# A change to a kernel

A Trainium2 kernel in Tile for eight cores. Each change is traced through the code before it is run; then its result is given, and at the end why.

## The inputs

From the reference program:

~~~python
kernel_name = 'mk_hybrid_d1_jaxref_r8_1bcb6a'
~~~

The reference program's inputs, by name, type and shape, before any split over the cores:

~~~text
L0_attn_a_hidden_states: bfloat16 [4, 512, 256]
L0_attn_a_Wq: bfloat16 [256, 256]
L0_attn_a_bq: bfloat16 [256]
L0_attn_a_Wk: bfloat16 [256, 256]
L0_attn_a_bk: bfloat16 [256]
L0_attn_a_Wv: bfloat16 [256, 256]
L0_attn_a_bv: bfloat16 [256]
L0_attn_a_Wo: bfloat16 [256, 256]
L0_attn_a_bo: bfloat16 [256]
L0_attn_a_latent_keys: bfloat16 [64, 256]
L0_attn_b_Wq: bfloat16 [256, 256]
L0_attn_b_Wk: bfloat16 [256, 256]
L0_attn_b_Wv: bfloat16 [256, 256]
L0_attn_b_Wo: bfloat16 [256, 256]
L0_attn_b_Wg1: bfloat16 [8, 256]
L0_attn_b_Wg2: bfloat16 [256, 8]
L0_attn_b_o_norm_weight: bfloat16 [8]
L0_ffn_Wsh_up: bfloat16 [2, 256, 128]
L0_ffn_Wsh_down: bfloat16 [2, 128, 256]
L0_ffn_Wrt_up: bfloat16 [16, 256, 128]
L0_ffn_Wrt_down: bfloat16 [16, 128, 256]
L0_ffn_W_router: bfloat16 [256, 16]
~~~

## The kernel

This version passes the check below. Lines that stand in the diff are not repeated here, as marked.

~~~python
import math
import numpy as np
import ml_dtypes
import concourse.bass as bass
from concourse import mybir
from concourse.replica_groups import get_cc_xor_peer_info
F32 = mybir.dt.float32
BF16 = mybir.dt.bfloat16
F16 = mybir.dt.float16
ALU = mybir.AluOpType
ACTF = mybir.ActivationFunctionType
AX = mybir.AxisListType
BIG = 1e30
MASK16 = 60000.0
N_EXP = 16
PTW = 768
OFF_A, OFF_B = 64, 576
Q_LO = (0, 64, 128, 192)
def input_shard_spec():
# ... lines 20 to 49 stand in the diff
    tri = np.where(np.arange(64)[None, :] >= (r % 64)[:, None], 3.0e38, 0.0)
    ind = (r[:, None] // 32 == np.arange(4)[None, :]) / 32.0
    m8 = (r[:, None] // 16 == np.arange(8)[None, :]) * 1.0
    m16 = (r[:, None] // 8 == np.arange(16)[None, :]) * 1.0
    kc = np.zeros((128, 4, 24), np.float32)
    for b in range(4):
        kc[r, b, 4 * b + r // 32] = -MASK16
        kc[:, b, 16] = 256.0
    e0 = np.zeros((128, 128), np.float32)
    e0[0] = 1.0
    rsc = np.where((r % 32 >= 8) & (r % 32 < 24), MASK16, 1.0).astype(np.float32)[:, None]
    t16 = np.concatenate([ident, ind, kc.reshape(128, 96), e0], 1).astype(np.float16)
    tb = np.concatenate([ident, tri, m8, m16], 1).astype(ml_dtypes.bfloat16)
    return t16, tb, rsc
def kernel(tc, ins, outs):
    from contextlib import ExitStack
    nc = tc.nc
    with ExitStack() as es:
        _body(tc, nc, ins, outs[0], es)
def _body(tc, nc, ins, out, es):
    V, S, G, T = nc.vector, nc.scalar, nc.gpsimd, nc.tensor
    W = {k.replace("L0_", ""): v for k, v in ins.items()}
    cpool = es.enter_context(tc.sbuf_pool(name="const", bufs=1))
    wpool = es.enter_context(tc.sbuf_pool(name="work", bufs=2))
    spool = es.enter_context(tc.sbuf_pool(name="small", bufs=4))
# ... lines 75 to 80 stand in the diff
        return psum.tile(shape, dt, tag="ps", name=name)
    prep_n = [0]
    def ps2(shape, dt=F32, name="psp"):
        prep_n[0] ^= 1
        return pacc.tile(shape, dt, tag=f"acc{prep_n[0]}", name=name)
    xown = ct([128, 2, 256], F16, name="xown")
    xpar = ct([128, 2, 256], F16, name="xpar")
    xkv = ct([128, 2, 4, 2, 64], F16, name="xkv")
    gath = ct([128, 2, 8, 256], name="gath")
    par = nc.sync.snap(nc.sync.partition_id() % 2)
    xin = ct([128, 2, 256], name="xin")
    xsrc = W["attn_a_hidden_states"][0].rearrange("(t i q s) d -> q t i s d", t=2, i=4, q=2, s=32)
    for t in range(2):
        nc.sync.dma_start(
            out=xin[:, t, :],
# ... lines 96 to 109 stand in the diff
    kconst = t16[:, 132:228].rearrange("p (b c) -> p b c", b=4)
    e0 = t16[:, 228:356]
    def load2(name, eng):
        t = ct([128, 2, 256], name="w_" + name)
        eng.dma_start(out=t[:], in_=W[name].rearrange("(t p) f -> p t f", p=128))
        return t
    nc.scalar.dma_start(out=tb[:], in_=tb_d[:])
    nc.scalar.dma_start(out=lat[:], in_=W["attn_a_latent_keys"][:, :])
    wq_a = load2("attn_a_Wq", nc.scalar)
    nc.scalar.dma_start(out=t16[:], in_=t16_d[:])
# ... lines 120 to 126 stand in the diff
    wr = ct([128, 2, 16], name="wr")
    nc.sync.dma_start(out=wr[:], in_=W["ffn_W_router"].rearrange("(p k) e -> p k e", k=2))
    wup = ct([128, 18, 2, 128], name="wup")
    wdn = ct([128, 18, 256], name="wdn")
    nc.sync.dma_start(out=wup[:, 0:2], in_=W["ffn_Wsh_up"].rearrange("e (p k) d -> p e k d", k=2))
    nc.sync.dma_start(out=wdn[:, 0:2], in_=W["ffn_Wsh_down"].rearrange("e p h -> p e h"))
    wq_b = load2("attn_b_Wq", nc.sync)
    wk_b = load2("attn_b_Wk", nc.sync)
    wv_b = load2("attn_b_Wv", nc.sync)
    wo_b = load2("attn_b_Wo", nc.sync)
    wg1 = ct([8, 256], name="wg1")
    nc.sync.dma_start(out=wg1[:], in_=W["attn_b_Wg1"][:, :])
    wg2 = ct([128, 2, 8], name="wg2")
    nc.sync.dma_start(out=wg2[:], in_=W["attn_b_Wg2"].rearrange("(t p) r -> p t r", p=128))
    for q in range(2):
        sl = slice(8 * q, 8 * q + 8)
# ... lines 143 to 187 stand in the diff
    latT = ct([128, 2, 64], name="latT")
# ... lines 189 to 195 stand in the diff
            op=ALU.mult,
# ... lines 197 to 238 stand in the diff
            T.matmul(pcm[:, k], lhsT=kslice(wv_a[:, j], k), rhs=woTa[:, j], start=(j == 0), stop=(j == 1))
    S.copy(out=cmat[:], in_=pcm[:])
# ... lines 241 to 346 stand in the diff
            pb = ps([128, 2, 256])
            for u in range(2):
                T.matmul(pb[:, u], lhsT=sel[:, 2 * i + u - 2], rhs=gT[:], start=True, stop=True)
            mid2 = cpool.tile([128, 2, 256], BF16, tag=f"mid2_{i}", name=f"mid2_{i}")
            V.tensor_tensor(out=mid2[:], in0=mids[i][:], in1=pb[:], op=ALU.mult)
            mids[i] = mid2
        def down(i, t):
# ... lines 354 to 384 stand in the diff
        inc0 = bin(peer.peer_dma_mask).count("1")
        cc.remote_dma(
            xpar[:].rearrange("p k t -> p (k t)"), xown[:].rearrange("p k t -> p (k t)"),
            remote_sem=cc.sems[0], pid=peer.peer_pid, routing_id=peer.peer_routing_id, dma_engine_mask=peer.peer_dma_mask,
        )
    cc.wait_inc(cc.sems[0], inc0, acquire=[xpar[:]])
# ... lines 391 to 476 stand in the diff
        sa = {(v, u): ps([128, 448], name="sa") for v in range(2) for u in range(2)}
        sb = [ps([128, 2, 192], name="sb") for u in range(2)]
        def mm(dst, v, u, k0, q0):
            T.matmul(dst, lhsT=KT[rr[u], g + v, k0:k0 + 128], rhs=QT[rr[u], g + v, q0:256], start=True, stop=True)
        for v in range(2):
            for u in range(2):
                mm(sa[v, u][:, 192:448], v, u, 0, 0)
            for u in range(2):
                mm(sa[v, u][:, 0:192], v, u, 128, 64)
            for u in range(2):
                S.activation(PT[:, 4 * (g + v) + j + u, 64:512], sa[v, u][:], ACTF.Exp)
        for v in range(2):
            for u in range(2):
                mm(sb[u][:, v, 64:192], v, u, 256, 128)
            for u in range(2):
                mm(sb[u][:, v, 0:64], v, u, 384, 192)
        for u in range(2):
            h0 = 4 * g + j + u
            hs = slice(h0, h0 + 5, 4)
            S.activation(PT[:, hs, 576:768], sb[u][:], ACTF.Exp)
            w1 = PT[0:64, hs, 64:448].rearrange("p h (a c) -> p h a c", a=2)[:, :, :, 0:64]
            w2 = PT[0:64, hs, 576:704].rearrange("p h (a c) -> p h a c", a=2)
            for w in (w1, w2):
                V.tensor_tensor(
                    out=w, in0=w, in1=tri[0:64].unsqueeze(1).unsqueeze(1).to_broadcast([64, 2, 2, 64]), op=ALU.min
                )
    def pv(p):
        g, j = 2 * (p // 2), 2 * (p % 2)
        for h in (4 * g + j, 4 * g + j + 1, 4 * g + j + 4, 4 * g + j + 5):
            for t, o, b, st, sp in (
                (0, 0, 1, True, False), (0, 256, 0, False, True),
                (1, 128, 1, True, False), (1, 384, 0, False, False), (1, 512, 3, False, False), (1, 640, 2, False, True),
            ):
# ... lines 510 to 551 stand in the diff
        for arm in tc.SwitchCoreId([mybir.EngineType.Pool], n=256):
            me = arm.logical % 8
            if me:
                peer = get_cc_xor_peer_info(arm.logical, me, node_id_4=arm.node_id_4)
                cc.remote_dma(
                    gath[:, t, me], x4[:, t],
                    remote_sem=cc.sems[1 + t], pid=peer.peer_pid, routing_id=peer.peer_routing_id,
                    dma_engine_mask=peer.peer_dma_mask,
                )
            else:
                n = 0
                for r in range(1, 8):
# ... lines 564 to 570 stand in the diff
        for r in range(1, 8):
            (nc.sync if r % 2 else nc.scalar).dma_start(out=ov[r // 2, r % 2, t], in_=gath[:, t, r])
~~~

## The check

Each version is built for the chip and then run in the instruction-level simulator with its race detector on. The run must end, and the outputs must be finite and agree with the reference within bounds. A version can fail by a data race, a semaphore race, a deadlock, NaN or inf, wrong values, a read of memory that it has not written, or a refusal by the build. The simulator fills memory that was never written with NaN and refuses most reads of bytes that still belong to an earlier tile. Tile gives a tile its slot at its first write; tiles of one tag take their slots in the order in which the code first writes them, while other ready work may be reordered; a deadlock over slots is found when the kernel is built.

## Change 1, to the kernel above

~~~diff
--- before.py
+++ after.py
@@ -20,30 +20,26 @@
     return {"L0_attn_a_hidden_states": (("core_a", "core_b"), None, None)}
 def _parity_tables():
     inv = 1.0 / 10000.0 ** (np.arange(0, 8, 2, dtype=np.float32) / np.float32(8))
-    out = np.zeros((2, 128, 128), np.float32)
+    fut = np.zeros((2, 128, 32), np.float32)
+    rot = np.zeros((2, 128, 6, 16), np.float32)
     r = np.arange(128)
+    def cs(chunk):
+        pos = (chunk * 32 + r % 32).astype(np.float32)
+        f = pos[:, None] * inv[None, :].astype(np.float32)
+        c, s = np.cos(f), np.sin(f)
+        return np.concatenate([c, c, -s, s], 1)
     for p in range(2):
         for t in range(2):
             chunk = 2 * (4 * t + r // 32) + p
-            pos = (chunk * 32 + r % 32).astype(np.float32)
-            f = pos[:, None] * inv[None, :].astype(np.float32)
-            c, s = np.cos(f), np.sin(f)
-            sc = np.float32(1.0 / math.sqrt(8))
-            out[p, :, 32 + t * 8:32 + t * 8 + 8] = np.concatenate([c, c], 1) * sc
-            out[p, :, 48 + t * 8:48 + t * 8 + 8] = np.concatenate([-s, s], 1) * sc
+            rot[p, :, t] = cs(chunk) * np.float32(1.0 / math.sqrt(8))
             for n in range(16):
                 b, w = n // 4, n % 4
                 kc = 2 * (2 * b + w % 2) + (p if w < 2 else 1 - p)
-                out[p, :, t * 16 + n] = np.where(kc == chunk, BIG, np.where(kc > chunk, -BIG, 0.0))
+                fut[p, :, t * 16 + n] = np.where(kc == chunk, BIG, np.where(kc > chunk, -BIG, 0.0))
         for b in range(4):
             w = r // 32
-            kc = 2 * (2 * b + w % 2) + np.where(w < 2, p, 1 - p)
-            pos = (kc * 32 + r % 32).astype(np.float32)
-            f = pos[:, None] * inv[None, :].astype(np.float32)
-            c, s = np.cos(f), np.sin(f)
-            out[p, :, 64 + b * 8:64 + b * 8 + 8] = np.concatenate([c, c], 1)
-            out[p, :, 96 + b * 8:96 + b * 8 + 8] = np.concatenate([-s, s], 1)
-    return out
+            rot[p, :, 2 + b] = cs(2 * (2 * b + w % 2) + np.where(w < 2, p, 1 - p))
+    return fut, rot.reshape(2, 128, 96).astype(np.float16)
 def _const_tables():
     r = np.arange(128)
     ident = np.eye(128, dtype=np.float32)
@@ -75,6 +71,7 @@
     mpool = es.enter_context(tc.sbuf_pool(name="mid", bufs=4))
     psum = es.enter_context(tc.psum_pool(name="psum", bufs=6))
     pacc = es.enter_context(tc.psum_pool(name="pacc", bufs=1))
+    ET = mybir.EngineType
     def ct(shape, dt=BF16, name=None):
         return cpool.tile(shape, dt, name=name)
     def ps(shape, dt=F32, name="ps"):
@@ -96,14 +93,17 @@
             in_=xsrc[bass.ds(par, 1), t].rearrange("q i s d -> (q i) s d"),
         )
     t16_np, tb_np, rsc_np = _const_tables()
+    fut_np, rot_np = _parity_tables()
     tb_d = nc.inline_tensor(tb_np, name="const_bf16")
     t16_d = nc.inline_tensor(t16_np, name="const_f16")
     rsc_d = nc.inline_tensor(rsc_np, name="const_f32")
-    ptab_d = nc.inline_tensor(_parity_tables(), name="parity_tables")
+    fut_d = nc.inline_tensor(fut_np, name="future_tables")
+    rot_d = nc.inline_tensor(rot_np, name="rope_tables")
     tb = ct([128, tb_np.shape[1]], name="tb")
     t16 = ct([128, t16_np.shape[1]], F16, name="t16")
     rsc = ct([128, 1], F32, name="rsc")
-    ptab = ct([128, 128], F32, name="ptab")
+    fut = ct([128, 32], F32, name="fut")
+    rot = ct([128, 96], F16, name="rot")
     lat = ct([64, 256], name="lat")
     ident, tri, m8, m16 = tb[:, 0:128], tb[:, 128:192], tb[:, 192:200], tb[:, 200:216]
     ident16, ind = t16[:, 0:128], t16[:, 128:132]
@@ -120,7 +120,7 @@
     bqv = ct([128, 2, 2], name="bqv")
     nc.scalar.dma_start(out=bqv[:, 0, :], in_=W["attn_a_bq"].rearrange("(t p) -> p t", p=128))
     wo_a = load2("attn_a_Wo", nc.scalar)
-    wv_a = load2("attn_a_Wv", nc.scalar)
+    wv_a = load2("attn_a_Wv", nc.sync)
     nc.sync.dma_start(out=bqv[:, 1, :], in_=W["attn_a_bv"].rearrange("(t p) -> p t", p=128))
     bo = ct([1, 256], name="bo")
     nc.sync.dma_start(out=bo[:], in_=W["attn_a_bo"].rearrange("(o f) -> o f", o=1))
@@ -143,45 +143,50 @@
         nc.sync.dma_start(out=wup[:, 2 + 8 * q:10 + 8 * q], in_=W["ffn_Wrt_up"][sl].rearrange("e (p k) d -> p e k d", k=2))
         nc.sync.dma_start(out=wdn[:, 2 + 8 * q:10 + 8 * q], in_=W["ffn_Wrt_down"][sl].rearrange("e p h -> p e h"))
     nc.sync.dma_start(out=rsc[:], in_=rsc_d[:])
-    nc.sync.dma_start(out=ptab[:], in_=ptab_d[bass.ds(par, 1)].rearrange("q p f -> (q p) f"))
+    nc.sync.dma_start(out=fut[:], in_=fut_d[bass.ds(par, 1)].rearrange("q p f -> (q p) f"))
+    nc.sync.dma_start(out=rot[:], in_=rot_d[bass.ds(par, 1)].rearrange("q p f -> (q p) f"))
     onorm = ct([128, 8], name="onorm")
     nc.sync.dma_start(out=onorm[:], in_=W["attn_b_o_norm_weight"][:].partition_broadcast(128))
-    V.memset(gath[:], 0.0)
+    G.memset(gath[:], 0.0)
     cc = es.enter_context(tc.collective(replica_groups=[list(range(8))], shared_outs=[xpar[:], gath[:]], sems=3))
-    mhalf = ct([128, 1], F32, name="mhalf")
+    es.enter_context(tc.manual_schedule(engines={ET.PE, ET.Activation, ET.DVE, ET.Pool}))
+    mhalf = ct([128, 16], F32, name="mhalf")
     V.memset(mhalf[:], -0.5)
-    rows = ct([128, 1280], F16, name="rows")
+    rows = ct([128, 256], F16, name="rows")
     V.memset(rows[:], 0.0)
     gpad = ct([128, 2, 128], F16, name="gpad")
     V.memset(gpad[:], 0.0)
-    Qt = ct([128, 2, 32, 32], F16, name="Qt")
-    V.memset(Qt[:], 0.0)
-    PT = ct([128, 32, PTW], name="PT")
-    V.memset(PT[:, :, 0:64], 0.0)
-    V.memset(PT[:, :, 512:576], 0.0)
     Vt = ct([128, 4, 32, 9], name="Vt")
     V.memset(Vt[:, :, :, 8:9], 1.0)
+    dummy = ct([128, 1], F32, name="dummy")
     def kslice(ap, k):
         return ap.rearrange("p (c k) -> p k c", k=2)[:, k]
-    def ln_tile(src, t, dsts):
-        st = spool.tile([128, 6], F32, name="st")
-        mv = spool.tile([128, 2], F32, name="mv")
-        V.bn_stats(out=st[:], in_=src[:, t])
-        V.bn_aggr(out=mv[:], in_=st[:])
-        rs = spool.tile([128, 1], F32, name="rs")
-        V.tensor_scalar(out=rs[:], in0=mv[:, 1:2], scalar1=1e-5, scalar2=None, op0=ALU.add)
-        G.tensor_tensor(out=rs[:], in0=rs[:], in1=mhalf[:], op=ALU.pow)
-        xn = wpool.tile([128, 256], F16, name="xn")
-        V.tensor_scalar(
-            out=xn[:], in0=src[:, t], scalar1=mv[:, 0:1], scalar2=rs[:], op0=ALU.subtract, op1=ALU.mult
-        )
-        px = ps([128, 2, 128], F16)
-        for k in range(2):
-            T.transpose(px[:, k], kslice(xn[:], k), ident16)
-        for eng, dst in dsts(px):
-            (S.copy if eng == "S" else V.tensor_copy)(out=dst[0], in_=dst[1])
     def tcols(t):
         return slice(t * 128, (t + 1) * 128)
+    class LN:
+        def __init__(self, src, t):
+            self.src, self.t = src[:, t], t
+        def stats(self):
+            st = spool.tile([128, 6], F32, name="st")
+            self.mv = spool.tile([128, 2], F32, name="mv")
+            V.bn_stats(out=st[:], in_=self.src)
+            V.bn_aggr(out=self.mv[:], in_=st[:])
+            self.rs = spool.tile([128, 1], F32, name="rs")
+            V.tensor_scalar(out=self.rs[:], in0=self.mv[:, 1:2], scalar1=1e-5, scalar2=None, op0=ALU.add)
+            G.tensor_tensor(out=self.rs[:], in0=self.rs[:], in1=mhalf[:, 0:1], op=ALU.pow)
+        def norm(self):
+            self.xn = wpool.tile([128, 256], F16, name="xn")
+            V.tensor_scalar(
+                out=self.xn[:], in0=self.src, scalar1=self.mv[:, 0:1], scalar2=self.rs[:], op0=ALU.subtract, op1=ALU.mult
+            )
+        def transpose(self):
+            self.px = ps([128, 2, 128], F16)
+            for k in range(2):
+                T.transpose(self.px[:, k], kslice(self.xn[:], k), ident16)
+        def rest(self, dst):
+            self.norm()
+            self.transpose()
+            V.tensor_copy(out=dst, in_=self.px[:])
     pt = ps([128, 2, 64], BF16)
     for j in range(2):
         T.transpose(pt[:, j], lat[:, j * 128:(j + 1) * 128], ident[0:64, 0:64])
@@ -189,7 +194,7 @@
     V.tensor_copy(out=latT[:], in_=pt[:])
     latbd = ct([128, 2, 8, 64], name="latbd")
     for j in range(2):
-        V.tensor_tensor(
+        (V, G)[j].tensor_tensor(
             out=latbd[:, j],
             in0=latT[:, j].unsqueeze(1).to_broadcast([128, 8, 64]),
             in1=m8.unsqueeze(2).to_broadcast([128, 8, 64]),
@@ -197,42 +202,101 @@
         )
     x1 = ct([128, 2, 256], F32, name="x1")
     xnT = ct([128, 2, 256], F16, name="xnT1")
-    for t in range(2):
-        ln_tile(xin, t, lambda px: [("V", (xnT[:, :, tcols(t)], px[:]))])
+    ln = [LN(xin, t) for t in range(2)]
+    ln[0].stats()
     amat = ct([128, 2, 1024], F16, name="amat")
     for j in range(2):
         for k in range(2):
             pa = ps([128, 512])
             T.matmul(pa[:], lhsT=kslice(wq_a[:, j], k), rhs=latbd[:, j], start=True, stop=True)
             S.activation(amat[:, k, j * 512:(j + 1) * 512], pa[:], ACTF.Copy, scale=0.25)
-    for j in range(2):
-        pc = ps([1, 512])
-        T.matmul(pc[:], lhsT=bqv[:, 0, j:j + 1], rhs=latbd[:, j], start=True, stop=True)
-        S.activation(rows[0:1, j * 512:(j + 1) * 512], pc[:], ACTF.Copy, scale=0.25)
-    def transpose_w(w, strided):
+    bqb = ct([128, 2, 128], name="bqb")
+    V.tensor_scalar(
+        out=bqb[:], in0=bqv[:, 0, :].unsqueeze(2).to_broadcast([128, 2, 128]), scalar1=0.25, scalar2=None, op0=ALU.mult
+    )
+    ln[0].rest(xnT[:, :, tcols(0)])
+    ln[1].stats()
+    ln[1].norm()
+    def transpose_w(w, strided, dst):
         pw = ps2([128, 2, 256], BF16)
         for a in range(2):
             for o in range(2):
                 src = kslice(w[:, o], a) if strided else w[:, o, a * 128:(a + 1) * 128]
                 T.transpose(pw[:, a, o * 128:(o + 1) * 128], src, ident)
-        return pw
-    pw = transpose_w(wo_a, False)
+        S.copy(out=dst, in_=pw[:])
+    w01 = [ct([128, 16, 64], F16, name=f"w01_{t}") for t in range(2)]
+    exs = [ct([128, 16, 64], F16, name=f"ex_{t}") for t in range(2)]
+    units = [(t, hh) for t in range(2) for hh in range(2)]
+    pls, v8s, d4s, rcs = {}, {}, {}, {}
+    def logits(t, hh):
+        pl = pls[t, hh] = ps([128, 8, 64])
+        for k in range(2):
+            T.matmul(pl[:], lhsT=xnT[:, k, tcols(t)], rhs=amat[:, k, hh * 512:(hh + 1) * 512], start=(k == 0), stop=False)
+        T.matmul(pl[:], lhsT=bqb[:, hh], rhs=latbd[:, hh], start=False, stop=True)
+    def maxes(t, hh):
+        pl = pls[t, hh]
+        v8 = v8s[t, hh] = ct([128, 8, 8], F32, name=f"v8_{t}{hh}")
+        for h in range(8):
+            V.max(out=v8[:, h], in_=pl[:, h])
+        nm = d4s[t, hh, 0] = ct([128, 8], F32, name=f"nm_{t}{hh}")
+        V.tensor_scalar(out=nm[:], in0=v8[:, :, 0], scalar1=-1.0, scalar2=None, op0=ALU.mult)
+        d4 = d4s[t, hh] = ct([128, 8, 4], F32, name=f"d4_{t}{hh}")
+        V.tensor_tensor(out=d4[:], in0=v8[:, :, 0:4], in1=v8[:, :, 0:1].to_broadcast([128, 8, 4]), op=ALU.subtract)
+        S.activation(d4[:], d4[:], ACTF.Exp)
+        for h in range(8):
+            S.activation(exs[t][:, hh * 8 + h], pl[:, h], ACTF.Exp, bias=nm[:, h:h + 1])
+    def mask(t, hh):
+        hsl = slice(hh * 8, hh * 8 + 8)
+        V.tensor_tensor(
+            out=w01[t][:, hsl], in0=pls[t, hh][:], in1=v8s[t, hh][:, :, 3:4].to_broadcast([128, 8, 64]), op=ALU.is_ge
+        )
+        s4 = spool.tile([128, 8], F32, name="s4")
+        rc = spool.tile([128, 8], F16, name="rc")
+        V.tensor_reduce(out=s4[:], in_=d4s[t, hh][:], axis=AX.X, op=ALU.add)
+        with nc.allow_low_precision("softmax weights are kept in fp16"):
+            V.reciprocal(out=rc[:], in_=s4[:])
+        V.tensor_tensor(
+            out=w01[t][:, hsl], in0=w01[t][:, hsl], in1=rc[:].unsqueeze(2).to_broadcast([128, 8, 64]), op=ALU.mult
+        )
+    def weigh(t, hh):
+        hsl = slice(hh * 8, hh * 8 + 8)
+        V.tensor_tensor(out=exs[t][:, hsl], in0=exs[t][:, hsl], in1=w01[t][:, hsl], op=ALU.mult)
+    wTs = [ct([128, 8, 128], F16, name=f"wT{t}") for t in range(2)]
+    def wtrans(t, q):
+        pq = ps([128, 4, 128], F16)
+        for u in range(4):
+            T.transpose(pq[:, u], exs[t][:, (4 * q + u) * 2:(4 * q + u) * 2 + 2, :], ident16)
+        (S.copy if q == 0 else V.tensor_copy)(out=wTs[t][:, 4 * q:4 * q + 4], in_=pq[:])
+    bmat = ct([128, 8, 256], F16, name="bmat")
+    cmat = ct([128, 2, 256], F16, name="cmat")
+    def attn_out(t):
+        po = ps([128, 256])
+        for k in range(2):
+            T.matmul(po[:], lhsT=xnT[:, k, tcols(t)], rhs=cmat[:, k], start=(k == 0), stop=False)
+        T.matmul(po[:], lhsT=e0, rhs=rows[:], start=False, stop=False)
+        for kt in range(8):
+            T.matmul(po[:], lhsT=wTs[t][:, kt], rhs=bmat[:, kt], start=False, stop=(kt == 7))
+        V.tensor_tensor(out=x1[:, t], in0=po[:], in1=xin[:, t], op=ALU.add)
+    logits(0, 0)
+    logits(0, 1)
+    ln[1].transpose()
+    V.tensor_copy(out=xnT[:, :, tcols(1)], in_=ln[1].px[:])
+    logits(1, 0)
+    logits(1, 1)
     woTa = ct([128, 2, 256], name="woTa")
-    S.copy(out=woTa[:], in_=pw[:])
-    bmat = ct([128, 8, 256], F16, name="bmat")
+    maxes(0, 0)
+    transpose_w(wo_a, False, woTa[:])
+    maxes(0, 1)
+    mask(0, 0)
     for kk in range(4):
         pb = ps2([128, 2, 256])
         for u in range(2):
             kt = 2 * kk + u
-            j = kt // 4
             T.matmul(
-                pb[:, u],
-                lhsT=latbd[:, j, (kt % 4) * 2:(kt % 4) * 2 + 2, :],
-                rhs=woTa[:, j],
+                pb[:, u], lhsT=latbd[:, kt // 4, (kt % 4) * 2:(kt % 4) * 2 + 2, :], rhs=woTa[:, kt // 4],
                 start=True, stop=True,
             )
         S.copy(out=bmat[:, 2 * kk:2 * kk + 2], in_=pb[:])
-    cmat = ct([128, 2, 256], F16, name="cmat")
     pcm = ps2([128, 2, 256])
     for k in range(2):
         for j in range(2):
@@ -241,106 +305,76 @@
     pbr = ps2([1, 256])
     for j in range(2):
         T.matmul(pbr[:], lhsT=bqv[:, 1, j:j + 1], rhs=woTa[:, j], start=(j == 0), stop=(j == 1))
-    V.tensor_tensor(out=rows[0:1, 1024:1280], in0=pbr[:], in1=bo[:], op=ALU.add)
-    w01 = [ct([128, 16, 64], F16, name=f"w01_{t}") for t in range(2)]
-    exs = [ct([128, 16, 64], F16, name=f"ex_{t}") for t in range(2)]
-    v8 = ct([128, 2, 16, 8], F32, name="v8")
-    units = [(t, hh) for t in range(2) for hh in range(2)]
-    pls = {}
-    for t, hh in units:
-        pl = ps([128, 8, 64])
-        pls[t, hh] = pl
-        for k in range(2):
-            T.matmul(pl[:], lhsT=xnT[:, k, tcols(t)], rhs=amat[:, k, hh * 512:(hh + 1) * 512], start=(k == 0), stop=False)
-        T.matmul(pl[:], lhsT=e0, rhs=rows[:, hh * 512:(hh + 1) * 512], start=False, stop=True)
-    for t, hh in units:
-        pl = pls[t, hh]
-        hsl = slice(hh * 8, hh * 8 + 8)
-        for h in range(8):
-            V.max(out=v8[:, t, hh * 8 + h], in_=pl[:, h])
-        vv = v8[:, t, hsl]
-        d4 = spool.tile([128, 8, 4], F32, name="d4")
-        s4 = spool.tile([128, 8], F32, name="s4")
-        nb = spool.tile([128, 8], F32, name="nb")
-        V.tensor_tensor(out=d4[:], in0=vv[:, :, 0:4], in1=vv[:, :, 0:1].to_broadcast([128, 8, 4]), op=ALU.subtract)
-        S.activation(d4[:], d4[:], ACTF.Exp)
-        V.tensor_reduce(out=s4[:], in_=d4[:], axis=AX.X, op=ALU.add)
-        S.activation(s4[:], s4[:], ACTF.Ln)
-        V.scalar_tensor_tensor(out=nb[:], in0=s4[:], scalar=-1.0, in1=vv[:, :, 0], op0=ALU.mult, op1=ALU.subtract)
-        V.tensor_tensor(out=w01[t][:, hsl], in0=pl[:], in1=vv[:, :, 3:4].to_broadcast([128, 8, 64]), op=ALU.is_ge)
-        for h in range(8):
-            S.activation(exs[t][:, hh * 8 + h], pl[:, h], ACTF.Exp, bias=nb[:, h:h + 1])
-        V.tensor_tensor(out=exs[t][:, hsl], in0=exs[t][:, hsl], in1=w01[t][:, hsl], op=ALU.mult)
-    for t in range(2):
-        wT = wpool.tile([128, 8, 128], F16, name="wT")
-        for q in range(2):
-            pq = ps([128, 4, 128], F16)
-            for u in range(4):
-                T.transpose(pq[:, u], exs[t][:, (4 * q + u) * 2:(4 * q + u) * 2 + 2, :], ident16)
-            if q == 0:
-                S.copy(out=wT[:, 0:4], in_=pq[:])
-            else:
-                V.tensor_copy(out=wT[:, 4:8], in_=pq[:])
-        po = ps([128, 256])
-        for k in range(2):
-            T.matmul(po[:], lhsT=xnT[:, k, tcols(t)], rhs=cmat[:, k], start=(k == 0), stop=False)
-        T.matmul(po[:], lhsT=e0, rhs=rows[:, 1024:1280], start=False, stop=False)
-        for kt in range(8):
-            T.matmul(po[:], lhsT=wT[:, kt], rhs=bmat[:, kt], start=False, stop=(kt == 7))
-        V.tensor_tensor(out=x1[:, t], in0=po[:], in1=xin[:, t], op=ALU.add)
+    maxes(1, 0)
+    V.tensor_tensor(out=rows[0:1], in0=pbr[:], in1=bo[:], op=ALU.add)
+    weigh(0, 0)
+    wtrans(0, 0)
+    mask(0, 1)
+    weigh(0, 1)
+    wtrans(0, 1)
+    maxes(1, 1)
+    mask(1, 0)
+    attn_out(0)
+    weigh(1, 0)
+    wtrans(1, 0)
+    ln = [LN(x1, t) for t in range(2)]
+    ln[0].stats()
+    mask(1, 1)
+    weigh(1, 1)
+    S.activation(dummy[:], exs[1][:, 15, 0:1], ACTF.Gelu)
+    wtrans(1, 1)
+    attn_out(1)
     sel = ct([128, 16, 128], F16, name="sel")
     G.tensor_copy(out=sel[:], in_=ident16[:, 0:16].unsqueeze(2).to_broadcast([128, 16, 128]))
+    Qt = ct([128, 2, 32, 32], F16, name="Qt")
+    Kt = ct([128, 4, 32, 32], F16, name="Kt")
+    PT = ct([128, 32, PTW], name="PT")
     wqg = ct([128, 2, 512], name="wqg")
     wkv = ct([128, 2, 512], name="wkv")
-    for w, dst in ((wq_b, wqg[:, :, 0:256]), (wk_b, wkv[:, :, 0:256]), (wv_b, wkv[:, :, 256:512])):
-        pw = transpose_w(w, True)
-        S.copy(out=dst, in_=pw[:])
-    pw = transpose_w(wo_b, False)
     woTb = ct([128, 2, 256], name="woTb")
-    S.copy(out=woTb[:], in_=pw[:])
-    pg = ps2([8, 256], BF16)
-    for o in range(2):
-        T.transpose(pg[:, o * 128:(o + 1) * 128], wg2[:, o], ident)
     wg2T = ct([8, 256], name="wg2T")
-    S.copy(out=wg2T[:], in_=pg[:])
-    pg2 = ps2([128, 2, 256])
-    for k in range(2):
-        T.matmul(pg2[:, k], lhsT=kslice(wg1[:], k), rhs=wg2T[:], start=True, stop=True)
-    S.copy(out=wqg[:, :, 256:512], in_=pg2[:])
-    def ffn(src, emit):
+    fill = [
+        lambda: transpose_w(wq_b, True, wqg[:, :, 0:256]),
+        lambda: transpose_w(wk_b, True, wkv[:, :, 0:256]),
+        lambda: transpose_w(wv_b, True, wkv[:, :, 256:512]),
+        lambda: transpose_w(wo_b, False, woTb[:]),
+    ]
+    def gate_weights():
+        pg = ps2([8, 256], BF16)
+        for o in range(2):
+            T.transpose(pg[:, o * 128:(o + 1) * 128], wg2[:, o], ident)
+        S.copy(out=wg2T[:], in_=pg[:])
+        pg2 = ps2([128, 2, 256])
+        for k in range(2):
+            T.matmul(pg2[:, k], lhsT=kslice(wg1[:], k), rhs=wg2T[:], start=True, stop=True)
+        S.copy(out=wqg[:, :, 256:512], in_=pg2[:])
+    def ffn(src, ln, fill, emit):
         xT = wpool.tile([128, 2, 256], F16, name="xT")
-        pr = None
+        gT = wpool.tile([128, 256], F16, name="gT")
+        pr = ps([128, 2, 16], name="pr")
         r8 = spool.tile([128, 2, 8], F32, name="r8")
         rn = spool.tile([128, 2], F32, name="rn")
-        rsum = spool.tile([128, 2], F32, name="rsum")
-        re = spool.tile([128, 2, 16], F32, name="re")
-        pg = None
-        gT = wpool.tile([128, 256], F16, name="gT")
-        for t in range(2):
-            ln_tile(src, t, lambda px: [("V", (xT[:, :, tcols(t)], px[:]))])
-            pr = ps([128, 16])
+        th = spool.tile([128, 2, 16], F32, name="th")
+        for t in range(2):
+            ln[t].rest(xT[:, :, tcols(t)])
+            if t == 0:
+                ln[1].stats()
             for k in range(2):
-                T.matmul(pr[:], lhsT=xT[:, k, tcols(t)], rhs=wr[:, k], start=(k == 0), stop=(k == 1))
-            V.max(out=r8[:, t], in_=pr[:])
-            V.tensor_scalar(out=rn[:, t:t + 1], in0=r8[:, t, 0:1], scalar1=-1.0, scalar2=None, op0=ALU.mult)
-            S.activation(re[:, t], pr[:], ACTF.Exp, bias=rn[:, t:t + 1], accum_out=rsum[:, t:t + 1])
-            V.reciprocal(out=rsum[:, t:t + 1], in_=rsum[:, t:t + 1])
-            V.scalar_tensor_tensor(
-                out=re[:, t], in0=pr[:], scalar=r8[:, t, 1:2], in1=re[:, t], op0=ALU.is_ge, op1=ALU.mult
-            )
-            V.tensor_scalar(out=gpad[:, t, 0:16], in0=re[:, t], scalar1=rsum[:, t:t + 1], scalar2=None, op0=ALU.mult)
-            pg = ps([128, 128], F16)
-            T.transpose(pg[:], gpad[:, t], ident16)
-            V.tensor_copy(out=gT[:, tcols(t)], in_=pg[:])
+                T.matmul(pr[:, t], lhsT=xT[:, k, tcols(t)], rhs=wr[:, k], start=(k == 0), stop=(k == 1))
+            for _ in range(2 if t == 0 else 9):
+                if fill:
+                    fill.pop(0)()
         acc = [pacc.tile([128, 256], F32, tag=f"acc{t}", name=f"acc{t}") for t in range(2)]
         mids = [None] * 9
-        pus = [None] * 9
         def up(i):
             pu = ps([128, 2, 256])
             for u in range(2):
                 for k in range(2):
                     T.matmul(pu[:, u], lhsT=wup[:, 2 * i + u, k], rhs=xT[:, k], start=(k == 0), stop=(k == 1))
-            mid = mpool.tile([128, 2, 256], BF16, name="mid")
+            if i == 0:
+                mid = cpool.tile([128, 2, 256], BF16, tag="mid2_0", name="mid2_0")
+            else:
+                mid = mpool.tile([128, 2, 256], BF16, name="mid")
             S.activation(mid[:], pu[:], ACTF.Gelu)
             mids[i] = mid
         def gate(i):
@@ -354,31 +388,67 @@
             for u in range(2):
                 e = 2 * i + u
                 T.matmul(acc[t][:], lhsT=mids[i][:, u, tcols(t)], rhs=wdn[:, e], start=(e == 0), stop=(e == 17))
+        for t in range(2):
+            V.max(out=r8[:, t], in_=pr[:, t])
+        V.tensor_scalar(out=rn[:], in0=r8[:, :, 0], scalar1=-0.5, scalar2=None, op0=ALU.mult)
+        for t in range(2):
+            S.activation(th[:, t], pr[:, t], ACTF.Tanh, scale=0.5, bias=rn[:, t:t + 1])
+        re = spool.tile([128, 2, 16], F32, name="re")
+        rsum = spool.tile([128, 2], F32, name="rsum")
+        V.tensor_scalar(out=re[:], in0=th[:], scalar1=-1.0, scalar2=1.0, op0=ALU.mult, op1=ALU.add)
+        V.reciprocal(out=re[:], in_=re[:])
+        V.scalar_tensor_tensor(out=re[:], in0=th[:], scalar=1.0, in1=re[:], op0=ALU.add, op1=ALU.mult)
+        V.tensor_reduce(out=rsum[:], in_=re[:], axis=AX.X, op=ALU.add)
+        V.reciprocal(out=rsum[:], in_=rsum[:])
+        for t in range(2):
+            V.scalar_tensor_tensor(
+                out=re[:, t], in0=pr[:, t], scalar=r8[:, t, 1:2], in1=re[:, t], op0=ALU.is_ge, op1=ALU.mult
+            )
+        V.tensor_tensor(out=gpad[:, :, 0:16], in0=re[:], in1=rsum[:].unsqueeze(2).to_broadcast([128, 2, 16]), op=ALU.mult)
         up(0)
         up(1)
+        up(2)
+        pg = ps([128, 256], F16)
+        for t in range(2):
+            T.transpose(pg[:, tcols(t)], gpad[:, t], ident16)
+        V.tensor_copy(out=gT[:], in_=pg[:])
         down(0, 0)
-        for i in range(2, 9):
+        gate(1)
+        for i in range(3, 9):
             up(i)
             gate(i - 1)
-            if i > 2:
-                down(i - 2, 0)
+            down(i - 2, 0)
         gate(8)
         down(7, 0)
-        down(8, 0)
-        emit(0, acc[0])
-        for i in range(9):
+        for i in range(8):
             down(i, 1)
+            if i == 2:
+                down(8, 0)
+                emit(0, acc[0])
+        down(8, 1)
         emit(1, acc[1])
     x2 = ct([128, 2, 256], F32, name="x2")
-    ffn(x1, lambda t, a: V.tensor_tensor(out=x2[:, t], in0=a[:], in1=x1[:, t], op=ALU.add))
-    Kt = ct([128, 4, 32, 32], F16, name="Kt")
+    ln3 = []
+    def emit1(t, a):
+        V.tensor_tensor(out=x2[:, t], in0=a[:], in1=x1[:, t], op=ALU.add)
+        ln3.append(LN(x2, t))
+        ln3[t].stats()
+        if t == 0:
+            ln3[t].norm()
+    fill.append(gate_weights)
+    ffn(x1, ln, fill, emit1)
+    G.memset(Qt[:], 0.0)
     for b in range(4):
         G.tensor_copy(out=Kt[:, b, :, 8:32], in_=kconst[:, b].unsqueeze(1).to_broadcast([128, 32, 24]))
+    V.memset(PT[:, :, 0:64], 0.0)
+    V.memset(PT[:, :, 512:576], 0.0)
     for t in range(2):
-        ln_tile(x2, t, lambda px: [
-            ("V", (xown[:, :, tcols(t)], px[:])),
-            ("S", (xkv[:, :, 2 * t:2 * t + 2, 0], px[:].rearrange("p k (b s) -> p k b s", b=2))),
-        ])
+        if t:
+            ln3[t].norm()
+        ln3[t].transpose()
+        px = ln3[t].px
+        V.tensor_copy(out=xown[:, :, tcols(t)], in_=px[:])
+        S.copy(out=xkv[:, :, 2 * t:2 * t + 2, 0], in_=px[:].rearrange("p k (b s) -> p k b s", b=2))
     inc0 = 16
     for arm in tc.SwitchCoreId([mybir.EngineType.Pool], n=256):
         peer = get_cc_xor_peer_info(arm.logical, 1, node_id_4=arm.node_id_4)
@@ -391,86 +461,99 @@
     qc = ct([128, 2, 256], F16, name="qc")
     kc = ct([128, 4, 256], F16, name="kc")
     sig = ct([128, 2, 256], F32, name="sig")
-    def rope(pq, dst, cmp, ctl, stl):
-        a = wpool.tile([128, 32, 8], F32, name="ra")
-        b = wpool.tile([128, 32, 8], F32, name="rb")
-        V.tensor_tensor(out=a[:], in0=pq, in1=ctl.unsqueeze(1).to_broadcast([128, 32, 8]), op=ALU.mult)
-        V.tensor_tensor(out=b[:, :, 0:4], in0=pq[:, :, 4:8], in1=stl[:, 0:4].unsqueeze(1).to_broadcast([128, 32, 4]), op=ALU.mult)
-        V.tensor_tensor(out=b[:, :, 4:8], in0=pq[:, :, 0:4], in1=stl[:, 4:8].unsqueeze(1).to_broadcast([128, 32, 4]), op=ALU.mult)
-        V.tensor_tensor(out=cmp, in0=a[:], in1=b[:], op=ALU.add)
-        G.tensor_copy(out=dst, in_=cmp)
-    pqc = None
+    def rope(pq, i, dst, cmp):
+        raw = wpool.tile([128, 32, 8], F16, name="raw")
+        S.copy(out=raw[:].rearrange("p h d -> p (h d)"), in_=pq)
+        a = wpool.tile([128, 32, 8], F16, name="ra")
+        b = wpool.tile([128, 32, 8], F16, name="rb")
+        c = rot[:, 16 * i:16 * i + 8]
+        s = rot[:, 16 * i + 8:16 * i + 16]
+        cv = cmp.rearrange("p (h d) -> p h d", d=8)
+        V.tensor_tensor(out=a[:], in0=raw[:], in1=c.unsqueeze(1).to_broadcast([128, 32, 8]), op=ALU.mult)
+        V.tensor_tensor(out=b[:, :, 0:4], in0=raw[:, :, 4:8], in1=s[:, 0:4].unsqueeze(1).to_broadcast([128, 32, 4]), op=ALU.mult)
+        V.tensor_tensor(out=b[:, :, 4:8], in0=raw[:, :, 0:4], in1=s[:, 4:8].unsqueeze(1).to_broadcast([128, 32, 4]), op=ALU.mult)
+        V.tensor_tensor(out=cv, in0=a[:], in1=b[:], op=ALU.add)
+        G.tensor_copy(out=dst, in_=cv)
     qTc = ct([128, 2, 256], F16, name="qTc")
+    pqgs = []
     for t in range(2):
         pqg = ps([128, 512])
+        pqgs.append(pqg)
         for k in range(2):
             T.matmul(pqg[:], lhsT=xown[:, k, tcols(t)], rhs=wqg[:, k], start=(k == 0), stop=(k == 1))
-        rope(
-            pqg[:, 0:256].rearrange("p (h d) -> p h d", d=8), Qt[:, t, :, 0:8], qc[:, t].rearrange("p (h d) -> p h d", d=8),
-            ptab[:, 32 + 8 * t:40 + 8 * t], ptab[:, 48 + 8 * t:56 + 8 * t],
-        )
-        S.activation(sig[:, t], pqg[:, 256:512], ACTF.Exp, scale=-1.0)
-        pqc = ps([128, 2, 128], F16)
+    for t in range(2):
+        rope(pqgs[t][:, 0:256], t, Qt[:, t, :, 0:8], qc[:, t])
+        S.activation(sig[:, t], pqgs[t][:, 256:512], ACTF.Tanh, scale=0.5)
+    S.activation(dummy[:], sig[:, 1, 0:1], ACTF.Exp)
+    V.tensor_copy(out=xkv[:, :, :, 1], in_=xpar[:].rearrange("p k (b s) -> p k b s", b=4))
+    V.scalar_tensor_tensor(
+        out=sig[:].rearrange("p t (h d) -> p (t h) d", d=8), in0=sig[:].rearrange("p t (h d) -> p (t h) d", d=8),
+        scalar=1.0, in1=onorm[:].unsqueeze(1).to_broadcast([128, 64, 8]), op0=ALU.add, op1=ALU.mult,
+    )
+    pqc = ps([128, 2, 256], F16)
+    for t in range(2):
         for f in range(2):
-            T.transpose(pqc[:, f], qc[:, t, 128 * f:128 * f + 128], ident16)
-        S.copy(out=qTc[:, :, tcols(t)], in_=pqc[:])
-    V.tensor_copy(out=xkv[:, :, :, 1], in_=xpar[:].rearrange("p k (b s) -> p k b s", b=4))
-    kbd = ct([128, 2, 16, 16], F16, name="kbd")
+            T.transpose(pqc[:, f, tcols(t)], qc[:, t, 128 * f:128 * f + 128], ident16)
+    S.copy(out=qTc[:], in_=pqc[:])
     pkm = pacc.tile([128, 2, 16], F32, tag="acc0", name="pkm")
+    def kmean(b):
+        for f in range(2):
+            T.matmul(pkm[:, f, 4 * b:4 * b + 4], lhsT=kc[:, b, 128 * f:128 * f + 128], rhs=ind, start=True, stop=True)
     for b in range(4):
         pkv = ps([128, 512])
         for k in range(2):
             T.matmul(pkv[:], lhsT=xkv[:, k, b], rhs=wkv[:, k], start=(k == 0), stop=(k == 1))
-        rope(
-            pkv[:, 0:256].rearrange("p (h d) -> p h d", d=8), Kt[:, b, :, 0:8], kc[:, b].rearrange("p (h d) -> p h d", d=8),
-            ptab[:, 64 + 8 * b:72 + 8 * b], ptab[:, 96 + 8 * b:104 + 8 * b],
-        )
+        rope(pkv[:, 0:256], 2 + b, Kt[:, b, :, 0:8], kc[:, b])
         S.copy(out=Vt[:, b, :, 0:8], in_=pkv[:, 256:512].rearrange("p (h d) -> p h d", d=8))
-        for f in range(2):
-            T.matmul(pkm[:, f, 4 * b:4 * b + 4], lhsT=kc[:, b, 128 * f:128 * f + 128], rhs=ind, start=True, stop=True)
+        if b:
+            kmean(b - 1)
+    kmean(3)
+    kbd = ct([128, 2, 16, 16], F16, name="kbd")
     for f in range(2):
         V.tensor_tensor(
             out=kbd[:, f], in0=pkm[:, f].unsqueeze(1).to_broadcast([128, 16, 16]),
             in1=m16.unsqueeze(2).to_broadcast([128, 16, 16]), op=ALU.mult,
         )
-    V.tensor_scalar(out=sig[:], in0=sig[:], scalar1=1.0, scalar2=None, op0=ALU.add)
-    V.reciprocal(out=sig[:], in_=sig[:])
-    G.tensor_tensor(
-        out=sig[:].rearrange("p t (h d) -> p (t h) d", d=8), in0=sig[:].rearrange("p t (h d) -> p (t h) d", d=8),
-        in1=onorm[:].unsqueeze(1).to_broadcast([128, 64, 8]), op=ALU.mult,
-    )
     KT = ct([128, 8, 512], F16, name="KT")
     QT = ct([128, 8, 256], F16, name="QT")
     g8 = ct([128, 2, 32, 8], F32, name="g8")
     thr = ct([128, 2, 32], F32, name="thr")
-    pgts = []
-    gts = []
+    gts = ct([128, 2, 32, 16], F32, name="gts")
+    pgts = {}
     for f in range(2):
-        hf = slice(16 * f, 16 * f + 16)
-        for t in range(2):
-            pgt = ps([128, 16, 16])
+        for t in range(2):
+            pgt = pgts[f, t] = ps([128, 16, 16])
             T.matmul(pgt[:], lhsT=qTc[:, f, tcols(t)], rhs=kbd[:, f], start=True, stop=True)
-            gt = wpool.tile([128, 16, 16], F32, name="gt")
+    def gate_add(f):
+        for t in range(2):
             V.tensor_tensor(
-                out=gt[:], in0=pgt[:], in1=ptab[:, 16 * t:16 * t + 16].unsqueeze(1).to_broadcast([128, 16, 16]), op=ALU.add
+                out=gts[:, t, 16 * f:16 * f + 16], in0=pgts[f, t][:],
+                in1=fut[:, 16 * t:16 * t + 16].unsqueeze(1).to_broadcast([128, 16, 16]), op=ALU.add,
             )
-            for h in range(16):
-                V.max(out=g8[:, t, 16 * f + h], in_=gt[:, h])
-            V.tensor_scalar(out=thr[:, t, hf], in0=g8[:, t, hf, 3], scalar1=-1e29, scalar2=None, op0=ALU.max)
-            V.tensor_tensor(
-                out=Qt[:, t, hf, 8:24], in0=gt[:], in1=thr[:, t, hf].unsqueeze(2).to_broadcast([128, 16, 16]), op=ALU.is_lt
-            )
+    def gating(gp):
+        hs = slice(8 * gp, 8 * gp + 8)
+        for t in range(2):
+            for h in range(8 * gp, 8 * gp + 8):
+                V.max(out=g8[:, t, h], in_=gts[:, t, h])
+        V.tensor_scalar(out=thr[:, :, hs], in0=g8[:, :, hs, 3], scalar1=-1e29, scalar2=None, op0=ALU.max)
+        V.tensor_tensor(
+            out=Qt[:, :, hs, 8:24], in0=gts[:, :, hs], in1=thr[:, :, hs].unsqueeze(3).to_broadcast([128, 2, 8, 16]), op=ALU.is_lt
+        )
+    def ktrans(gp):
+        pk = ps([128, 2, 512], F16, name="pk")
+        for v in range(2):
+            g = 2 * gp + v
+            for b in range(4):
+                T.transpose(pk[:, v, b * 128:(b + 1) * 128], Kt[:, b, 4 * g:4 * g + 4, :], ident16)
+        S.copy(out=KT[:, 2 * gp:2 * gp + 2], in_=pk[:])
+    def qtrans(gp):
+        pq = ps([128, 2, 256], F16, name="pq")
+        for v in range(2):
+            g = 2 * gp + v
+            for t in range(2):
+                T.transpose(pq[:, v, tcols(t)], Qt[:, t, 4 * g:4 * g + 4, :], ident16)
+        V.tensor_scalar(out=QT[:, 2 * gp:2 * gp + 2], in0=pq[:], scalar1=rsc[:], scalar2=None, op0=ALU.mult)
     po = [pacc.tile([128, 32, 9], F32, tag=f"acc{t}", name=f"po{t}") for t in range(2)]
-    def qk(g):
-        hs = slice(4 * g, 4 * g + 4)
-        pk = ps([128, 512], F16)
-        for b in range(4):
-            T.transpose(pk[:, b * 128:(b + 1) * 128], Kt[:, b, hs, :], ident16)
-        (S.copy if g < 2 else V.tensor_copy)(out=KT[:, g], in_=pk[:])
-        pq = ps([128, 256], F16)
-        for t in range(2):
-            T.transpose(pq[:, tcols(t)], Qt[:, t, hs, :], ident16)
-        V.tensor_scalar(out=QT[:, g], in0=pq[:], scalar1=rsc[:], scalar2=None, op0=ALU.mult)
     def scores(p):
         g, j = 2 * (p // 2), 2 * (p % 2)
         rr = [slice(32 * (j + u), 32 * (j + u) + 32) for u in range(2)]
@@ -510,42 +593,67 @@
                 T.matmul(po[t][:, h], lhsT=PT[:, h, o:o + 128], rhs=Vt[:, b, h], start=st, stop=sp)
     fin = ct([128, 2, 256], F16, name="fin")
     finT = ct([128, 2, 256], F16, name="finT")
-    def epilogue(f, t):
+    def epilogue(f, tail):
         hf = slice(16 * f, 16 * f + 16)
         fs = slice(128 * f, 128 * f + 128)
-        sq = wpool.tile([128, 16, 9], F32, name="sq")
-        S.activation(sq[:], po[t][:, hf], ACTF.Square)
-        ms = spool.tile([128, 16], F32, name="ms")
-        V.tensor_reduce(out=ms[:], in_=sq[:, :, 0:8], axis=AX.X, op=ALU.add)
-        V.scalar_tensor_tensor(out=ms[:], in0=sq[:, :, 8], scalar=8e-6, in1=ms[:], op0=ALU.mult, op1=ALU.add)
-        S.activation(ms[:], ms[:], ACTF.Ln, scale=0.125)
-        S.activation(ms[:], ms[:], ACTF.Exp, scale=-0.5)
-        on = wpool.tile([128, 16, 8], F32, name="on")
-        V.tensor_tensor(out=on[:], in0=po[t][:, hf, 0:8], in1=ms[:].unsqueeze(2).to_broadcast([128, 16, 8]), op=ALU.mult)
-        V.tensor_tensor(out=fin[:, t, fs], in0=on[:].rearrange("p h d -> p (h d)"), in1=sig[:, t, fs], op=ALU.mult)
-        pf = ps([128, 128], F16)
-        T.transpose(pf[:], fin[:, t, fs], ident16)
-        V.tensor_copy(out=finT[:, f, tcols(t)], in_=pf[:])
-    qk(0)
-    qk(1)
+        mss = []
+        for t in range(2):
+            sq = wpool.tile([128, 16, 9], F32, name="sq")
+            S.activation(sq[:], po[t][:, hf], ACTF.Square)
+            ms = spool.tile([128, 16], F32, name="ms")
+            V.tensor_reduce(out=ms[:], in_=sq[:, :, 0:8], axis=AX.X, op=ALU.add)
+            V.scalar_tensor_tensor(out=ms[:], in0=sq[:, :, 8], scalar=8e-6, in1=ms[:], op0=ALU.mult, op1=ALU.add)
+            if tail:
+                S.activation(ms[:], ms[:], ACTF.Sqrt, scale=0.5)
+            else:
+                V.tensor_scalar(out=ms[:], in0=ms[:], scalar1=0.5, scalar2=None, op0=ALU.mult)
+                G.tensor_tensor(out=ms[:], in0=ms[:], in1=mhalf[:], op=ALU.pow)
+            mss.append(ms)
+        yield
+        for t in range(2):
+            ms = mss[t]
+            if tail:
+                V.reciprocal(out=ms[:], in_=ms[:])
+            on = wpool.tile([128, 16, 8], F32, name="on")
+            V.tensor_tensor(out=on[:], in0=po[t][:, hf, 0:8], in1=ms[:].unsqueeze(2).to_broadcast([128, 16, 8]), op=ALU.mult)
+            V.tensor_tensor(out=fin[:, t, fs], in0=on[:].rearrange("p h d -> p (h d)"), in1=sig[:, t, fs], op=ALU.mult)
+            pf = ps([128, 128], F16)
+            T.transpose(pf[:], fin[:, t, fs], ident16)
+            V.tensor_copy(out=finT[:, f, tcols(t)], in_=pf[:])
+    gate_add(0)
+    ktrans(0)
+    ktrans(1)
+    gating(0)
+    qtrans(0)
+    gate_add(1)
+    ktrans(2)
+    ktrans(3)
+    ep = epilogue(0, False)
     for p in range(8):
         scores(p)
         if p % 2 == 0 and p < 6:
-            qk(p + 2)
-            qk(p + 3)
+            gating(p // 2 + 1)
+            qtrans(p // 2 + 1)
         if p >= 1:
             pv(p - 1)
         if p == 5:
-            epilogue(0, 0)
-            epilogue(0, 1)
+            next(ep)
+        if p == 7:
+            next(ep, None)
+    S.activation(dummy[:], PT[:, 31, 767:768], ACTF.Sqrt)
     pv(7)
+    for _ in epilogue(1, True):
+        S.activation(dummy[:], mhalf[:, 0:1], ACTF.Gelu)
     x3 = ct([128, 2, 256], F32, name="x3")
+    ln5 = []
     for t in range(2):
-        epilogue(1, t)
         pw = ps([128, 256])
         for f in range(2):
             T.matmul(pw[:], lhsT=finT[:, f, tcols(t)], rhs=woTb[:, f], start=(f == 0), stop=(f == 1))
         V.tensor_tensor(out=x3[:, t], in0=pw[:], in1=x2[:, t], op=ALU.add)
+        ln5.append(LN(x3, t))
+        if t == 0:
+            ln5[t].stats()
     x4 = ct([128, 2, 256], name="x4")
     def emit2(t, a):
         V.tensor_tensor(out=x4[:, t], in0=a[:], in1=x3[:, t], op=ALU.add)
@@ -564,7 +672,7 @@
                     p = get_cc_xor_peer_info(arm.logical + r, r, node_id_4=arm.node_id_4)
                     n += bin(p.peer_dma_mask).count("1")
                 cc.wait_inc(cc.sems[1 + t], n, acquire=[gath[:, t]])
-    ffn(x3, emit2)
+    ffn(x3, ln5, [], emit2)
     ov = out.rearrange("b (t i q s) d -> b q t i s d", t=2, i=4, q=2, s=32)
     for t in range(2):
         nc.sync.dma_start(out=ov[0, 0, t], in_=x4[:, t])
~~~

### Trace

**1. Inventory.**
- Tables: `ptab` becomes `fut` [128,32] F32 and `rot` [128,96] F16. `wv_a` moves to the sync queue. `gath` is cleared by `G`.
- `manual_schedule` fixes the order of PE, Activation, DVE and Pool. `mhalf` widens to 16 columns and `rows` shrinks to 256. The `Qt`/`PT` clears move later.
- `ln_tile` becomes class `LN`. Half of `latbd` goes to `G`. The bias enters the logits through `bqb`.
- Attention A becomes `logits/maxes/mask/weigh/wtrans/attn_out`: tag `ps` (6 banks), `wTs`, `v8_*`, `d4_*`.
- `ffn` takes `ln` and `fill`. The router goes through Tanh. `mid2_0` is in `cpool`. `down` is reordered.
- Rope runs in F16, `sig` uses Tanh, and `gts`, `ktrans`, `qtrans` and a generator `epilogue` are new.

**2. Tables.** `cs` returns c,c,-s,s, 4 columns each, so 16. `rot[p, :, t]` fills slots 0,1 and `2 + b` fills slots 2 to 5, in all 6*16 = 96 columns. `rope` reads `rot[:, 16*i:16*i+8]` and the next 8, with i = t or `2 + b`. The query scale 1/sqrt(8) is on slots 0,1 only, as before. `fut` keeps `t*16 + n`, and the reader takes `fut[:, 16*t:16*t+16]`. DMA dtypes match (F16 to F16), so no cast is asked of a sync-queue DMA. Right.

**3. Does the fixed order deadlock on `ps` in attention A?** First writes in code order: `pt` slot 1, four `pa` 2 to 5, `px` of ln[0] 6, pl00 1, pl01 2, `px` of ln[1] 3, pl10 4, pl11 5.
- `wtrans` takes one tile per call: (0,0) slot 6, (0,1) slot 3, whose px of ln[1] was last read by the copy into `xnT`, ahead of it on DVE.
- `attn_out(0)` takes slot 1 (pl00), freed by `mask(0, 0)`, which comes earlier. For `wtrans(1,0)` slot 2 (pl01) is free, released by `mask(0, 1)`, which comes earlier.
- For `wtrans(1,1)` slot 3 is free too, released by the copy in `wtrans(0, 1)`. `attn_out(1)` has slot 4 (pl10) at the latest, released by `mask(1, 0)` before it.

Every release stands earlier in its queue than the instruction needing the slot, so no cycle forms.

**4. Do cross-engine waits circle here?** PE `logits(1, 0)` needs `xnT` from DVE, copied after `ln[1].transpose()`. DVE has `ln[1].norm()` ahead, which needs the Pool `pow`. `bmat` matmuls need `S.copy` of `woTa`; ahead of that on Activation are `maxes(0,0)` exps, needing pl00 and DVE's `nm`, both earlier. `rows` is added on DVE after `maxes(1, 0)`; its `pbr` matmul waits on nothing later. All edges point backwards.

**5. Are the attention A values equal?** `bqb[:, hh]` holds 0.25*bq in all 128 columns, so `lhsT.T @ latbd` gives each row the old bias row. It closes the group begun with `start=(k == 0)`. Old weights were exp(x-max-ln s); now exp(x-max) times `w01`, itself the 0/1 mask times 1/s4. Same product. `exs` stays at most 1 in F16. The F16 reciprocal sits under `allow_low_precision`. `mask` has one PSUM input, `pls`. `e0` row 0 times `rows` adds the output bias. The G half of `latbd` reads only SBUF, and the Trainium skill bars GpSimd from PSUM alone.

**6. Router.** (1+tanh(y/2))/(1-tanh(y/2)) = e^y with y = x-max: `scale=0.5`, `rn` = -0.5*max; `re` = 1-th, reciprocal, times (th+1). y is at most 0, so 1-th lies in [1,2] and no division by zero occurs. `rsum` is taken before `is_ge` masks, as the old `accum_out` was. `pr` holds two closed groups in one bank; the second `start` clears bits, not data, as the Trainium skill's PSUM page states, so t=0's logits survive.

**7. FFN slots and sums.** px0 a, pr b, px1 c, pu0 d, pu1 e, pu2 f, pg a, first gate `pb` c: px1 was last read by the DVE copy in `ln[1].rest` before. `fill` uses acc0/acc1 and is exhausted (2, then 3 entries) before `down(0, 0)`. The loop runs i = 3..8 with `down(1..6, 0)`, then `down(7, 0)`, then `down(8, 0)` inside the second loop at i == 2. acc0 therefore sees e = 0..17 once, and acc1 sees 0..15 then 16,17. `mid` never needs more than 4: tile 0 moved to `mid2_0`, whose second-FFN write follows all earlier reads. `ln[1].stats()` reads `x1`/`x3` [:,1], written before `ffn` starts.

**8. Late clears.** `G.memset(Qt[:], 0.0)` precedes rope's copies and the `is_lt` writes, so columns 24:32 are defined for `qtrans`. `PT` columns 0:64 and 512:576 are cleared on DVE before any `pv`; exps write 64:512 and 576:768. The union is 0:768. `Kt` 8:32 comes from `kconst` and 0:8 from rope.

**9. Pool in order against the collective.** Pool runs the `pow`s, memset and `Kt` copies, then sends and waits. Both peers send before waiting, so neither holds the other. In `emit2` only the `me == 0` core waits, and no sender needs it. `gath` is still cleared before `tc.collective`; that call's internals are not printed.

**10. Gate scaling.** `sig` is now (tanh(x/2)+1)*onorm = 2*sigmoid*onorm. The norm uses (0.5*ms)^-0.5 in place of (0.125*ms)^-0.5, half as large. The factors cancel in both arms (`pow`, and `Sqrt` then `reciprocal`).

**11. MoBA order.** pgts A,B,C,D; pk E,F; pq A (freed by `gate_add(0)`); then pk B and another free slot, at the latest C, which is freed by `gate_add(1)`, issued just before. `pk` is 2*512*2 = 2048 bytes, exactly one bank. Scores at p=2,4,6 need `qtrans` 1,2,3, issued at p=0,2,4. `gating(2)` needs `gts` heads 16+, added before the loop.

**12. Does `epilogue(0)` run too early?** `pv(0..3)` cover heads 0 to 15, and `next(ep)` at p == 5 follows `pv(4)`. The Square reads po while later pv writes share the bank; tracked same-bank dependencies order those accesses. The remainder runs at p == 7. For f=1, `pv(7)` precedes. `dummy` reads `PT[:, 31, 767]`, written by `scores(7)` (hs 27,31), and it is positive.

**13. F16 rope.** `raw` and products are rounded to F16, while `qc`/`kc` were F16 already. The added error is about 5e-4 relative; a near-tie in block choice could flip, but such rounding existed before.

**14. Weighing.** Added space is small: `gts` 4096, `bqb` 512, `mid2_0` 1024, against `rows` down 2048 and `gt`, `ra`, `rb` reduced. The riskiest new access is the slot reuse by `wtrans(1, 1)` under fixed order, closed by releases that come earlier. No fault is found, so a pass is expected; the residual risk is tolerance and the scheduling context.

Verdict before the run: it passes the check (chance of passing: 82 in 100).

### Result

The version passed the check.

## Why change 1 passed

A near version read memory that it had not written, or went out of bounds:

~~~text
concourse.bass_interp.WorkerFailure: Worker process crashed during simulation: 1 (exit code 1), 2 (exit code 1), 3 (exit code 1), 4 (exit code 1), 5 (exit code 1), 6 (exit code 1), 7 (exit code 1), 8 (exit code 1)
Worker 1 raised RuntimeError: Attempt to read data for sbuf tensor wqg_470 (id: 87) accessed memory that's partially uninitialized
(The other workers' errors are in this exception's `raised`, and on stderr.)
~~~

From that version to this one:

~~~diff
--- before.py
+++ after.py
@@ -362,5 +362,5 @@
             for k in range(2):
                 T.matmul(pr[:, t], lhsT=xT[:, k, tcols(t)], rhs=wr[:, k], start=(k == 0), stop=(k == 1))
-            for _ in range(2):
+            for _ in range(2 if t == 0 else 9):
                 if fill:
                     fill.pop(0)()
~~~

The change defers five pieces of weight preparation into `fill`. Four are `transpose_w` calls in the list; the fifth comes from `fill.append(gate_weights)`. They run only when `ffn(x1, ln, fill, emit1)` pops them.

The near version's `for _ in range(2):` ran for t = 0 and t = 1, so it popped 2 + 2 = 4 entries. The last entry, `gate_weights`, never ran. It alone contains `S.copy(out=wqg[:, :, 256:512], in_=pg2[:])`. The `wq_b` entry had written `wqg[:, :, 0:256]`, so half of the tile was defined.

Likely the failing read is `T.matmul(pqg[:], lhsT=xown[:, k, tcols(t)], rhs=wqg[:, k], ...)`, which takes all 512 columns. The message names tensor `wqg_470` and says "partially uninitialized"; it does not name the instruction.

In this version `range(2 if t == 0 else 9)` with `if fill:` pops 2 and then the remaining 3, so every column is written before that matmul. The second call passes `[]`, so nothing is left over from it. The kernel before the change wrote that `wqg` half inline, with no list to drain.

The deciding rule comes from the check as stated and from the message: most reads of unwritten memory are refused, as the near version's read of `wqg` was.

On a chip. No chip run of this version is shown, and a pass in the simulator leaves that open.

The trace in hindsight. The forecast was right. Step 7 decided it: "exhausted (2, then 3 entries)" is the correct count of 4 + 1 entries, though it did not name `wqg` as the tile that depends on it. Step 14 named a different access, the slot reuse by `wtrans(1, 1)`, as the riskiest.

Step 9 is false in "then sends and waits": without `block_collective=True`, `cc.wait_inc` executes nothing on Pool, and later accesses of `xpar` or `gath[:, t]` on that core wait for the count.

Step 12 is false in "it is positive": column 767 holds query 255 against the four key blocks of b = 2. That query keeps its own block and, barring ties, three others, so at least one of those four is masked by -60000 * 60000 and its exponential is 0. `Sqrt` of 0 is harmless, and `dummy` is not used.

The pass shows that step 13's rounding stays within the bounds for the check's inputs; it does not show that no block choice flipped. Step 9 rested partly on the unprinted collective internals.

To carry over. When a change moves writes into a list of deferred calls, count the entries, late appends included, against the pops over all trips, and match each entry to the first full-width read of the tile it writes.
